# A change to a kernel

A Trainium2 kernel in Tile. Each change is traced through the code before it is run; then its result is given, and at the end why.

## The inputs

From the reference program:

~~~python
kernel_name = 'mk_adj_resnorm_d4_adj_256_c5a1b3'
~~~

The reference program's inputs, by name, type and shape:

~~~text
x: float32 [3327, 256]
adj: float32 [3327, 3327]
L0_gnn_W: float32 [256, 512]
L1_gnn_gcn_w: float32 [256, 256]
L1_gnn_gcn_b: float32 [256]
L1_gnn_ln_g: float32 [256]
L1_gnn_ln_b: float32 [256]
L1_gnn_w_in: float32 [256, 1024]
L1_gnn_conv_w: float32 [512, 4]
L1_gnn_conv_b: float32 [512]
L1_gnn_w_xp: float32 [512, 48]
L1_gnn_w_dt: float32 [16, 512]
L1_gnn_b_dt: float32 [512]
L1_gnn_A_log: float32 [512, 16]
L1_gnn_D_skip: float32 [512]
L1_gnn_w_out: float32 [512, 256]
L2_gnn_W: float32 [256, 256]
L2_gnn_attn_src: float32 [1, 256]
L2_gnn_attn_dst: float32 [1, 256]
L3_gnn_W1: float32 [64, 256]
L3_gnn_W2: float32 [64, 64]
L3_gnn_W3: float32 [64, 256]
L3_gnn_U1: float32 [2, 256, 256]
L3_gnn_U2: float32 [2, 256, 256]
L3_gnn_ln_g: float32 [256]
L3_gnn_ln_b: float32 [256]
~~~

## The kernel

This version passes the check below. Parts that the changes do not touch are left out, as marked.

~~~python
import math
from contextlib import ExitStack
import concourse.bass as bass
import concourse.tile as tile
from concourse import mybir
from concourse.masks import make_identity
from concourse._compat import with_exitstack
F32 = mybir.dt.float32
BF16 = mybir.dt.bfloat16
I32 = mybir.dt.int32
AF = mybir.ActivationFunctionType
ALU = mybir.AluOpType
AX = mybir.AxisListType
PSUM = bass.MemoryType.PSUM
P = 128
D = 256
EPS = 1e-5
JH = 13
JC = 9
JS = 6
WC = 384
DI = 512
NG = DI // P
DS = 16
DTR = 16
DA = 64
TOP_P = 0.9
NEG = -1e30
LN15 = math.log(1.5)
SEG = 104
RP0, RPT = 6, 7
TIES = 16
UNDER = 24.0
KC = 416
@with_exitstack
def gnn_kernel(ctx: ExitStack, tc: tile.TileContext, n: int, a: dict, out: bass.AP):
    nc = tc.nc
    nt = -(-n // P)
    npad = nt * P
    consts = ctx.enter_context(tc.tile_pool(name="consts", bufs=1))
    keep = ctx.enter_context(tc.tile_pool(name="keep", bufs=1))
    small = ctx.enter_context(tc.tile_pool(name="small", bufs=4))
    ident = consts.tile([P, P], F32, name="ident")
    make_identity(nc, ident)
    eps_t = consts.tile([P, 1], F32, name="eps_t")
    nc.vector.memset(eps_t, EPS)
    rdeg = consts.tile([P, nt], F32, name="rdeg")
    X = keep.tile([P, nt, D], F32, name="X")
    def load(pool, name):
        t = pool.tile(list(a[name].shape), F32, name=name)
        nc.sync.dma_start(t, a[name])
        return t
    def load_row(pool, name):
        src = a[name]
        t = pool.tile([P, D], F32, name=name)
        nc.sync.dma_start(t, bass.AP(tensor=src.tensor, offset=src.offset, ap=[[0, P], [1, D]]))
        return t
    def rstd_of(dst, var):
        std = small.tile([P, var.shape[1]], F32, name="std")
        nc.scalar.activation(std, var, AF.Sqrt, bias=eps_t)
        nc.vector.reciprocal(dst, std)
    def stats(mv, y):
        st = small.tile([P, 6], F32, name="bnst")
        nc.vector.bn_stats(st, y)
        nc.vector.bn_aggr(mv, st)
    def standardize(dst, y, mean, rstd):
        nc.vector.tensor_scalar(dst, y, mean, rstd, op0=ALU.subtract, op1=ALU.mult)
    def layernorm(dst, y):
        mv = small.tile([P, 2], F32, name="mv")
        stats(mv, y)
        rs = small.tile([P, 1], F32, name="rs")
        rstd_of(rs, mv[:, 1:2])
        standardize(dst, y, mv[:, 0:1], rs)
    def transposed(pool, psum, src, name):
        pt = psum.tile([P, D // P, P], F32, name="ps")
        for k in range(D // P):
            nc.tensor.transpose(pt[:, k, :], src[:, k * P:(k + 1) * P], ident)
        t = pool.tile([P, D // P, P], F32, name=name)
        nc.scalar.copy(t, pt)
        return t
    def aggregate(atp, psum, it, rhs, cols, jh=JH):
        acc = psum.tile([P, cols], F32, name="acc")
        for j0 in range(0, nt, jh):
            m = min(jh, nt - j0)
            at = atp.tile([P, jh, P], F32, name="at")
            nc.sync.dma_start(at[:, :m, :], a["adjT"][it][:, j0:j0 + m, :])
            for j in range(m):
                nc.tensor.matmul(acc, at[:, j, :], rhs[:, j0 + j, :],
                                 start=(j0 + j == 0), stop=(j0 + j == nt - 1))
        return acc
    def attend(pool, psum, w, rhs):
        acc = psum.tile([P, D], F32, name="acc")
        for j0 in range(0, nt, 4):
            m = min(4, nt - j0)
            pt = psum.tile([P, 4, P], F32, name="ps")
            for j in range(m):
                nc.tensor.transpose(pt[:, j, :], w[:, (j0 + j) * P:(j0 + j + 1) * P], ident)
            wt = pool.tile([P, 4, P], F32, name="wt", bufs=3)
            nc.scalar.copy(wt[:, :m, :], pt[:, :m, :])
            for j in range(m):
                nc.tensor.matmul(acc, wt[:, j, :], rhs[:, j0 + j, :],
                                 start=(j0 + j == 0), stop=(j0 + j == nt - 1))
        return acc
    with tc.tile_pool(name="l01", bufs=1) as xpool:
        X0 = xpool.tile([P, nt, D], F32, name="X0")
        with tc.tile_pool(name="l0", bufs=1) as pool, tc.tile_pool(name="l0w", bufs=2) as work, \
                tc.tile_pool(name="l0at", bufs=4) as atp, \
                tc.tile_pool(name="l0p", bufs=2, space=PSUM) as psum:
            xa = pool.tile([P, nt, D + 1], F32, name="xa")
# ... lines 110 to 112 left out
            for it in range(nt):
                xt = work.tile([P, D // P, P], F32, name="xt")
                nc.sync.dma_start(xt, a["xT"][:, :, it * P:(it + 1) * P])
                acc = aggregate(atp, psum, it, xa, D + 1)
                deg = small.tile([P, 1], F32, name="deg")
                nc.vector.tensor_scalar_add(deg, acc[:, D:D + 1], 1.0)
                nc.vector.reciprocal(rdeg[:, it:it + 1], deg)
                m = work.tile([P, D], F32, name="m")
                nc.vector.tensor_scalar_mul(m, acc[:, :D], rdeg[:, it:it + 1])
                mt = transposed(work, psum, m, "mt")
                po = psum.tile([P, D], F32, name="po")
                for k in range(4):
                    nc.tensor.matmul(po, xt[:, k, :] if k < 2 else mt[:, k - 2, :], w0[:, k, :],
                                     start=(k == 0), stop=(k == 3))
                y = work.tile([P, D], F32, name="y")
                nc.vector.tensor_add(y, po, xa[:, it, :D])
                layernorm(X0[:, it, :], y)
        with tc.tile_pool(name="l1b", bufs=1) as wpool, tc.tile_pool(name="l1aw", bufs=2) as cwork, \
                tc.tile_pool(name="l1at", bufs=3) as atp, tc.tile_pool(name="l1c", bufs=2) as ch, \
                tc.tile_pool(name="l1t", bufs=4) as tmp, tc.tile_pool(name="l1s", bufs=3) as work, \
                tc.tile_pool(name="l1p", bufs=2, space=PSUM) as psum, \
                tc.tile_pool(name="l1q", bufs=1, space=PSUM) as cpsum, \
                tc.tile_pool(name="l1y", bufs=1, space=PSUM) as ypsum:
            gw = load(wpool, "gcn_w")
            gb = wpool.tile([1, D], F32, name="gcn_b")
            nc.sync.dma_start(gb, bass.AP(tensor=a["gcn_b"].tensor, offset=a["gcn_b"].offset, ap=[[0, 1], [1, D]]))
            one = wpool.tile([1, P], F32, name="one")
            nc.vector.memset(one, 1.0)
            def by_channel(name):
                t = wpool.tile([P, D // P], F32, name=name)
                nc.sync.dma_start(t, bass.AP(tensor=a[name].tensor, offset=a[name].offset, ap=[[1, P], [P, D // P]]))
                return t
            g1, b1 = by_channel("ln1_g"), by_channel("ln1_b")
            w_in, conv_w, conv_b, w_xp, w_dt, b_dt, d_skip, w_out, A = (
                load(wpool, x) for x in
                ("w_in", "conv_w", "conv_b", "w_xp", "w_dt", "b_dt", "D_skip", "w_out", "A_log"))
            nc.scalar.activation(A, A, AF.Exp)
            nc.vector.tensor_scalar_mul(A, A, -1.0)
            carry = wpool.tile([P, DS, NG], F32, name="carry")
            nc.vector.memset(carry, 0.0)
            last = wpool.tile([P, NG, 3], F32, name="last")
            nc.vector.memset(last, 0.0)
            R = DTR + 2 * DS
            nch = -(-npad // WC)
            hTs = {}
            def scratch(name):
                return tmp.tile([P, NG, 3 + WC], F32, name="t")
            def convolve():
                for it in range(nt):
                    c, i = divmod(it * P, WC)
                    if i == 0:
                        hTs[c] = ch.tile([P, D // P, WC], F32, name="hT")
                    acc = cpsum.tile([P, D], F32, name="acc")
                    for j in range(nt):
                        if j % JC == 0:
                            m = min(JC, nt - j)
                            at = atp.tile([P, JC, P], F32, name="at")
                            nc.sync.dma_start(at[:, :m, :], a["adjT"][it][:, j:j + m, :])
                        nc.tensor.matmul(acc, at[:, j % JC, :], X0[:, j, :], start=(j == 0), stop=(j == nt - 1))
                        if j % JS == JS - 1:
                            yield it
                    m = cwork.tile([P, D], F32, name="m")
                    nc.scalar.copy(m, acc)
                    mt = transposed(cwork, cpsum, m, "mt")
                    po = cpsum.tile([P, D], F32, name="acc")
                    for k in range(2):
                        nc.tensor.matmul(po, mt[:, k, :], gw[:, k, :], start=(k == 0), stop=False)
                    nc.tensor.matmul(po, one, gb, start=False, stop=True)
                    h = cwork.tile([P, D], F32, name="h")
                    nc.scalar.activation(h, po, AF.Relu)
                    mv = small.tile([P, 2], F32, name="mv")
                    stats(mv, h)
                    rs = small.tile([P, 1], F32, name="rs")
                    rstd_of(rs, mv[:, 1:2])
                    standardize(h, h, mv[:, 0:1], rs)
                    pt = cpsum.tile([P, D // P, P], F32, name="ps")
                    for k in range(2):
                        nc.tensor.transpose(pt[:, k, :], h[:, k * P:(k + 1) * P], ident)
                        nc.scalar.activation(hTs[c][:, k, i:i + P], pt[:, k, :], AF.Identity,
                                             scale=g1[:, k:k + 1], bias=b1[:, k:k + 1])
                    yield it + 1
            stream = convolve()
            done = 0
            def pump(steps=1, tiles=0):
                nonlocal done
                while steps > 0 or done < min(tiles, nt):
                    t = next(stream, None)
                    if t is None:
                        return
                    done, steps = t, steps - 1
            def project(c, g, w):
                ps = psum.tile([P, WC], F32, name="ps")
                for k in range(2):
                    nc.tensor.matmul(ps[:, :w], w_in[:, k, g * P:(g + 1) * P], hTs[c][:, k, :w],
                                     start=(k == 0), stop=(k == 1))
                return ps[:, :w]
            def head(c):
                w = min(WC, npad - c * WC)
                xc = scratch("xc")
                nc.vector.tensor_copy(xc[:, :, :3], last)
                u = ch.tile([P, NG, WC], F32, name="u")[:, :, :w]
                for g in range(NG):
                    nc.scalar.copy(xc[:, g, 3:3 + w], project(c, g, w))
                    ug = u[:, g, :]
                    nc.vector.tensor_scalar(ug, xc[:, g, 0:w], conv_w[:, g, 0:1], conv_b[:, g:g + 1],
                                            op0=ALU.mult, op1=ALU.add)
                    for k in range(1, 4):
                        nc.vector.scalar_tensor_tensor(ug, xc[:, g, k:k + w], conv_w[:, g, k:k + 1], ug,
                                                       op0=ALU.mult, op1=ALU.add)
                nc.vector.tensor_copy(last, xc[:, :, w:w + 3])
                nc.scalar.activation(u, u, AF.Silu)
                ps = psum.tile([P, WC], F32, name="ps")
                for g in range(NG):
                    nc.tensor.matmul(ps[:R, :w], w_xp[:, g, :], u[:, g, :],
                                     start=(g == 0), stop=(g == NG - 1))
                dbc = ch.tile([R, WC], F32, name="dbc")
                nc.scalar.copy(dbc[:, :w], ps[:R, :w])
                dt = ch.tile([P, NG, WC], F32, name="dt")[:, :, :w]
                e, e1 = scratch("e")[:, :, :w], scratch("e1")[:, :, :w]
                for g in range(NG):
                    ps = psum.tile([P, WC], F32, name="ps")
                    nc.tensor.matmul(ps[:, :w], w_dt[:, g * P:(g + 1) * P], dbc[:DTR, :w],
                                     start=True, stop=True)
                    nc.scalar.activation(dt[:, g, :], ps[:, :w], AF.Identity, bias=b_dt[:, g:g + 1])
                    nc.scalar.activation(e[:, g, :], ps[:, :w], AF.Abs, bias=b_dt[:, g:g + 1])
                nc.scalar.activation(e, e, AF.Exp, scale=-1.0)
                nc.vector.tensor_scalar_add(e1, e, 1.0)
                nc.vector.scalar_tensor_tensor(e, e1, 1.0, e, op0=ALU.subtract, op1=ALU.subtract)
                nc.scalar.activation(e1, e1, AF.Ln)
                nc.vector.tensor_sub(e1, e1, e)
                nc.vector.scalar_tensor_tensor(dt, dt, 0.0, e1, op0=ALU.max, op1=ALU.add)
                du = ch.tile([P, NG, WC], F32, name="du")[:, :, :w]
                nc.vector.tensor_mul(du, dt, u)
                return u, dbc, dt, du
            def scan(dbc, dt, du, s, ys):
                w = dt.shape[2]
                bc = []
                for r in (DTR + s, DTR + DS + s):
                    ps = psum.tile([P, WC], F32, name="ps")
                    nc.tensor.matmul(ps[:, :w], ident[:R, r:r + 1].to_broadcast([R, P]), dbc[:, :w],
                                     start=True, stop=True)
                    row = work.tile([P, 1, WC], F32, name="row", bufs=4)
                    nc.scalar.copy(row[:, 0, :w], ps[:, :w])
                    bc.append(row[:, :, :w].to_broadcast([P, NG, w]))
                dA = work.tile([P, NG, WC], F32, name="dA", bufs=2)[:, :, :w]
                for g in range(NG):
                    nc.scalar.activation(dA[:, g, :], dt[:, g, :], AF.Exp, scale=A[:, g, s:s + 1])
                h = work.tile([P, NG, WC], F32, name="h")[:, :, :w]
                nc.vector.tensor_mul(h, du, bc[0])
                for g in range(NG):
                    nc.vector.tensor_tensor_scan(h[:, g, :], dA[:, g, :], h[:, g, :], initial=carry[:, s, g:g + 1],
                                                 op0=ALU.mult, op1=ALU.add)
                nc.vector.tensor_copy(carry[:, s, :], h[:, :, w - 1])
                nc.vector.tensor_mul(h, h, bc[1])
                for g in range(NG):
                    nc.tensor.matmul(ys[g][:, :w], ident, h[:, g, :], start=(s == 0), stop=(s == DS - 1))
            def tail(c, u, ys):
                w = u.shape[2]
                sz, y = scratch("sz")[:, :, :w], scratch("y")[:, :, :w]
                for g in range(NG):
                    nc.scalar.activation(sz[:, g, :], project(c, NG + g, w), AF.Silu)
                for g in range(NG):
                    nc.vector.scalar_tensor_tensor(y[:, g, :], u[:, g, :], d_skip[:, g:g + 1], ys[g][:, :w],
                                                   op0=ALU.mult, op1=ALU.add)
                nc.vector.tensor_mul(y, y, sz)
                nt_c = w // P
                xo = cwork.tile([P, WC // P, D], F32, name="xo")
                mv = small.tile([P, WC // P, 2], F32, name="mvc")
                for i in range(nt_c):
                    po = psum.tile([P, WC], F32, name="ps")[:, :D]
                    for g in range(NG):
                        nc.tensor.matmul(po, y[:, g, i * P:(i + 1) * P], w_out[:, g, :],
                                         start=(g == 0), stop=(g == NG - 1))
                    nc.vector.tensor_add(xo[:, i, :], X0[:, c * WC // P + i, :], po)
                    stats(mv[:, i, :], xo[:, i, :])
                rs = small.tile([P, WC // P], F32, name="rsc")
                rstd_of(rs[:, :nt_c], mv[:, :nt_c, 1])
                for i in range(nt_c):
                    nc.gpsimd.tensor_scalar(X[:, c * WC // P + i, :], xo[:, i, :], mv[:, i, 0:1], rs[:, i:i + 1],
                                            op0=ALU.subtract, op1=ALU.mult)
            tw = WC // P
            pump(tiles=tw + 1)
            nxt = head(0)
            for c in range(nch):
                u, dbc, dt, du = nxt
                ys = [ypsum.tile([P, WC], F32, name=f"y{g}") for g in range(NG)]
                for s in range(DS):
                    scan(dbc, dt, du, s, ys)
                    pump()
                    if s == 9 and c + 1 < nch:
                        pump(tiles=(c + 2) * tw)
                        nxt = head(c + 1)
                tail(c, u, ys)
    with tc.tile_pool(name="l2", bufs=1) as pool, tc.tile_pool(name="l2w", bufs=2) as work, \
            tc.tile_pool(name="l2p", bufs=3, space=PSUM) as psum:
        wg = load(pool, "gat_w")
        asr, ads = (load_row(pool, x) for x in ("attn_src", "attn_dst"))
        H = pool.tile([P, nt, D], F32, name="H")
        col = pool.tile([P, nt, 2], F32, name="col")
        src = pool.tile([P, npad], F32, name="src")
        mv_all = pool.tile([P, nt, 2], F32, name="mv_all")
        rs_all = pool.tile([P, nt], F32, name="rs_all")
        for it in range(nt):
            xt = transposed(work, psum, X[:, it, :], "xt")
            po = psum.tile([P, D], F32, name="acc")
            for k in range(2):
                nc.tensor.matmul(po, xt[:, k, :], wg[:, k, :], start=(k == 0), stop=(k == 1))
            nc.scalar.copy(H[:, it, :], po)
            for k, v in enumerate((asr, ads)):
                scr = work.tile([P, D], F32, name="scr")
                nc.vector.scalar_tensor_tensor(scr, H[:, it, :], 1.0, v, op0=ALU.mult, op1=ALU.mult,
                                               accum_out=col[:, it, k:k + 1])
        for j0 in range(0, nt, 4):
            m = min(4, nt - j0)
            pt = psum.tile([P, 4, P], F32, name="ps")
            for j in range(m):
                nc.tensor.transpose(pt[:, j, :], col[:, j0 + j, 0:1].to_broadcast([P, P]), ident)
            nc.scalar.copy(src[:, j0 * P:(j0 + m) * P], pt[:, :m, :].rearrange("p a b -> p (a b)"))
        for it in range(nt):
            ad = work.tile([P, n], F32, name="ad")
            nc.sync.dma_start(ad, a["adj"][it * P:(it + 1) * P, :])
            s = work.tile([P, npad], F32, name="s", bufs=3)
            if npad > n:
                nc.vector.memset(s[:, n:], 0.0)
            sn = s[:, :n]
            nc.scalar.activation(sn, src[:, :n], AF.Identity, bias=col[:, it, 1:2])
            nc.vector.scalar_tensor_tensor(sn, sn, 0.2, sn, op0=ALU.mult, op1=ALU.max)
            nc.vector.scalar_tensor_tensor(sn, ad, 0.0, sn, op0=ALU.is_gt, op1=ALU.mult)
            neg = small.tile([P, 1], F32, name="neg")
            nc.vector.reduce_max(neg, sn, axis=AX.X)
            nc.vector.tensor_scalar_mul(neg, neg, -1.0)
            nc.scalar.activation(sn, sn, AF.Exp, bias=neg)
            den = small.tile([P, 1], F32, name="den")
            nc.vector.scalar_tensor_tensor(sn, ad, 0.0, sn, op0=ALU.is_gt, op1=ALU.mult, accum_out=den)
            nc.vector.tensor_scalar_add(den, den, 1e-8)
            nc.vector.reciprocal(den, den)
            acc = attend(work, psum, s, H)
            o = work.tile([P, D], F32, name="o")
            nc.vector.tensor_scalar_mul(o, acc, den)
            ex = work.tile([P, D], F32, name="ex")
            nc.vector.tensor_scalar_min(ex, o, 0.0)
            nc.scalar.activation(ex, ex, AF.Exp)
            nc.vector.scalar_tensor_tensor(o, o, 0.0, X[:, it, :], op0=ALU.max, op1=ALU.add)
            nc.vector.scalar_tensor_tensor(X[:, it, :], ex, -1.0, o, op0=ALU.add, op1=ALU.add)
            stats(mv_all[:, it, :], X[:, it, :])
        rstd_of(rs_all, mv_all[:, :, 1])
        for it in range(nt):
            standardize(X[:, it, :], X[:, it, :], mv_all[:, it, 0:1], rs_all[:, it:it + 1])
    with tc.tile_pool(name="l3", bufs=1) as pool, tc.tile_pool(name="l3s", bufs=4) as sm:
        w1, u1, u2 = (load(pool, x) for x in ("W1", "U1", "U2"))
        w2 = pool.tile([DA, 2 * DA], F32, name="w2")
        w3 = pool.tile([P, 2, 2 * DA], F32, name="w3")
# ... lines 365 to 369 left out
        pw = pool.tile([P, 23], F32, name="pw")
        for k in range(23):
            nc.vector.memset(pw[:, k:k + 1], 2.0 ** -(k + 1))
        ones = pool.tile([P, 8 * RPT], F32, name="ones")
        nc.vector.memset(ones, 1.0)
        count = pool.tile([P, TIES], F32, name="count")
        for k in range(TIES):
            nc.vector.memset(count[:, k:k + 1], k)
        valid = pool.tile([P, 1], F32, name="valid")
        if npad > n:
            nc.vector.reduce_sum(valid, ident[:, P - (npad - n):], axis=AX.X)
            nc.vector.tensor_scalar(valid, valid, -1.0, 1.0, op0=ALU.mult, op1=ALU.add)
        else:
            nc.vector.memset(valid, 1.0)
        Xa = pool.tile([P, nt, D], F32, name="Xa")
        Xf = pool.tile([P, nt, D], F32, name="Xf")
        nseg = npad // SEG
        def keys(work, psum, xs):
            kT = pool.tile([2 * DA, half], F32, name="kT")
            for it in range(nt):
                xt = transposed(work, psum, xs[:, it, :], "xt")
                pk = psum.tile([2 * DA, P], F32, name="ps")
                for k in range(2):
                    nc.tensor.matmul(pk, w3[:, k, :], xt[:, k, :], start=(k == 0), stop=(k == 1))
                a, j = (0, it) if it * P < half else (DA, it - half // P)
                nc.scalar.copy(kT[a:a + DA, j * P:(j + 1) * P], pk[a:a + DA, :])
            return kT
        def query(work, psum, xs, it):
            xt = transposed(work, psum, xs[:, it, :], "xt")
            p1 = psum.tile([DA, P], F32, name="ps")
            for k in range(2):
                nc.tensor.matmul(p1, w1[:, k, :], xt[:, k, :], start=(k == 0), stop=(k == 1))
            q1 = work.tile([DA, P], F32, name="q1")
            nc.scalar.copy(q1, p1)
            p2 = psum.tile([2 * DA, P], F32, name="ps")
            nc.tensor.matmul(p2, w2, q1, start=True, stop=True)
            q = work.tile([2 * DA, P], F32, name="q")
            nc.scalar.copy(q, p2)
            return q
        def logits(work, psum, xs, kT, it, bufs):
            q = query(work, psum, xs, it)
            e = work.tile([P, npad], F32, name="e", bufs=bufs)
            if npad > n:
                nc.gpsimd.memset(e[:, n:], NEG)
            for c0 in range(0, half, KC):
                for a in (0, DA):
                    c = c0 + (half if a else 0)
                    w = min(KC, n - c)
                    pl = psum.tile([P, 512], F32, name="ps")
                    nc.tensor.matmul(pl[:, :w], q[a:a + DA, :], kT[a:a + DA, c0:c0 + w], start=True, stop=True)
                    nc.scalar.copy(e[:, c:c + w], pl[:, :w])
            return e
        def segment_tops(work, z):
            cand = work.tile([P, nseg * 8], F32, name="cand")
            for s in range(nseg):
                nc.vector.max(cand[:, s * 8:(s + 1) * 8], z[:, s * SEG:(s + 1) * SEG])
            return cand
        def ranked(work, cand, rounds):
            top = work.tile([P, 8 * RPT], F32, name="top")
            for r in range(rounds):
                nc.vector.max(top[:, r * 8:(r + 1) * 8], cand)
                if r + 1 < rounds:
                    nc.vector.match_replace(cand, top[:, r * 8:(r + 1) * 8], cand, NEG)
            return top
        def exponentials(e, mx, total):
            neg = sm.tile([P, 1], F32, name="neg")
            nc.vector.tensor_scalar(neg, mx, -1.0, LN15, op0=ALU.mult, op1=ALU.add)
            nc.scalar.activation(e, e, AF.Exp, bias=neg, accum_out=total)
            return neg
        def crossing(work, v, top, k, base, lim):
            cs = work.tile([P, 8 * RPT], F32, name="cs")
            nc.vector.tensor_tensor_scan(cs[:, :k], ones[:, :k], top[:, :k], initial=base, op0=ALU.mult, op1=ALU.add)
            vs = work.tile([P, 8 * RPT], F32, name="vs")
            nc.vector.scalar_tensor_tensor(vs[:, :k], cs[:, :k], lim, top[:, :k], op0=ALU.is_ge, op1=ALU.mult)
            nc.vector.reduce_max(v, vs[:, :k], axis=AX.X)
            return cs
        def limit(total):
            lim = sm.tile([P, 1], F32, name="lim")
            nc.vector.tensor_scalar_mul(lim, total, TOP_P)
            return lim
        def search_short(work, e, total, v, kept):
            top = ranked(work, segment_tops(work, e), RP0)
            k = 8 * RP0
            neg = exponentials(e, top[:, 0:1], total)
            nc.scalar.activation(top[:, :k], top[:, :k], AF.Exp, bias=neg)
            crossing(work, v, top, k, 0.0, limit(total))
            nc.vector.scalar_tensor_tensor(e, e, v, e, op0=ALU.is_ge, op1=ALU.mult, accum_out=kept)
        def search_long(work, e, total, v, kept):
            m8 = sm.tile([P, 8], F32, name="m8")
            nc.vector.max(m8, e)
            hneg = sm.tile([P, 1], F32, name="hneg")
            nc.vector.tensor_scalar(hneg, m8[:, 0:1], -0.5, LN15 / 2, op0=ALU.mult, op1=ALU.add)
            junk = work.tile([P, npad], BF16, name="ajunk", bufs=1)
            root = sm.tile([P, 1], F32, name="root")
            nc.scalar.activation(junk, e, AF.Exp, bias=hneg, scale=0.5, accum_out=root)
            exponentials(e, m8[:, 0:1], total)
            lim = limit(total)
            def t1(name):
                return sm.tile([P, 1], F32, name=name)
# ... lines 469 to 472 left out
            z = work.tile([P, npad], F32, name="z", bufs=1)
            djunk = work.tile([P, npad], BF16, name="djunk", bufs=1)
            def over(c, m):
                nc.vector.scalar_tensor_tensor(djunk, e, c, e, op0=ALU.is_ge, op1=ALU.mult, accum_out=m)
            m1, m2, sg = t1("m1"), t1("m2"), t1("sg")
            nc.scalar.activation(junk, e, AF.Sign, bias=c1, scale=-1.0, accum_out=sg)
            over(c1, m1)
            rc = t1("rc")
            nc.vector.reciprocal(rc, c1)
            na, k1 = t1("na"), t1("k1")
            nc.vector.tensor_scalar(na, m1, lim, rc, op0=ALU.subtract, op1=ALU.mult)
            nc.vector.tensor_scalar(k1, sg, -0.5, npad / 2, op0=ALU.mult, op1=ALU.add)
            den, nu, p, q = t1("den"), t1("nu"), t1("p"), t1("q")
            nc.vector.tensor_scalar(den, k1, 0.5, UNDER, op0=ALU.mult, op1=ALU.add)
# ... lines 487 to 517 left out
            r, rep = t1("r"), sm.tile([P, TIES], F32, name="rep")
# ... lines 519 to 526 left out
        def normalizer(kept, total):
            rt = sm.tile([P, 1], F32, name="rt")
            nc.vector.reciprocal(rt, total)
            f = sm.tile([P, 1], F32, name="f")
            nc.vector.tensor_scalar(f, kept, rt, 1e-12, op0=ALU.mult, op1=ALU.max)
            nc.vector.reciprocal(f, f)
            nc.vector.tensor_mul(f, f, rt)
            return f
        def attention(work, psum, dst, xs, e, total, kept):
            f = normalizer(kept, total)
            acc = attend(work, psum, e, xs)
            nc.scalar.mul(dst, acc, f)
        def top_p(work, e, total):
            lim = limit(total)
            junk = work.tile([P, n], BF16, name="junk", bufs=1)
            c = sm.tile([P, 1], F32, name="c")
            nc.vector.memset(c, 2.0 ** -7)
            d = sm.tile([P, 1], F32, name="d")
            mass = sm.tile([P, 1], F32, name="mass")
            def over():
                nc.vector.scalar_tensor_tensor(junk, e, c, e, op0=ALU.is_ge, op1=ALU.mult, accum_out=mass)
# ... lines 548 to 552 left out
            bits = sm.tile([P, 23], F32, name="bits")
# ... lines 554 to 560 left out
            ties = sm.tile([P, 1], F32, name="ties")
# ... lines 562 to 565 left out
            r = work.tile([P, n], F32, name="rank", bufs=1)
# ... lines 567 to 569 left out
            kept = sm.tile([P, 1], F32, name="kept")
            nc.vector.scalar_tensor_tensor(e, e, 1.0, r, op0=ALU.mult, op1=ALU.mult, accum_out=kept)
            return kept
        def attention_any(work, psum, dst, xs, kT, it):
            e = logits(work, psum, xs, kT, it, 1)
            m8 = sm.tile([P, 8], F32, name="m8")
            nc.vector.max(m8, e)
            total = sm.tile([P, 1], F32, name="total")
            exponentials(e, m8[:, 0:1], total)
            kept = top_p(work, e[:, :n], total)
            f = normalizer(kept, total)
            acc = attend(work, psum, e, xs)
            nc.scalar.mul(dst, acc, f)
        def diffuse(work, atp, psum, dst, xs, it):
            acc = aggregate(atp, psum, it, xs, D, 9)
            t = work.tile([P, D], F32, name="t")
            nc.vector.tensor_add(t, acc, xs[:, it, :])
            nc.vector.tensor_scalar_mul(dst, t, rdeg[:, it:it + 1])
        def finish(work, psum, it, xf2, xa2):
            pz = psum.tile([P, D], F32, name="acc")
# ... lines 590 to 593 left out
            h = work.tile([P, D], F32, name="h")
# ... lines 595 to 602 left out
        def unresolved(psum, tot_all, v_all, kept_all):
            tol = 4e-6
            a = sm.tile([P, nt], F32, name="fa", bufs=1)
            f1 = sm.tile([P, nt], F32, name="f1", bufs=1)
            f2 = sm.tile([P, nt], F32, name="f2", bufs=1)
# ... lines 608 to 614 left out
            pf = psum.tile([1, nt], F32, name="ps")
            nc.tensor.matmul(pf, ones[:, 0:1], f1, start=True, stop=True)
            fl = pool.tile([1, nt + 1], I32, name="fl")
            nc.vector.tensor_copy(fl[:, :nt], pf)
            s = sm.tile([1, 1], F32, name="fs", bufs=1)
# ... lines 620 to 622 left out
        def sums(name):
            return pool.tile([P, nt], F32, name=name)
        def one_pass(xs, search, step):
            tot_all, v_all, kept_all = sums("tot_all"), sums("v_all"), sums("kept_all")
            with tc.tile_pool(name="l3w", bufs=2) as work, tc.tile_pool(name="l3at", bufs=3) as atp, \
                    tc.tile_pool(name="l3p", bufs=3, space=PSUM) as psum:
                kT = keys(work, psum, xs)
                def ahead(it):
                    e = logits(work, psum, xs, kT, it, 3)
                    search(work, e, tot_all[:, it:it + 1], v_all[:, it:it + 1], kept_all[:, it:it + 1])
                    return e
# ... lines 634 to 641 left out
            with tc.If(bad > 0):
                for it in range(nt):
                    b = nc.values_load(fl[0:1, it:it + 1])
                    with tc.If(b > 0):
                        with tc.tile_pool(name="l3w", bufs=2) as work, tc.tile_pool(name="l3at", bufs=2) as atp, \
                                tc.tile_pool(name="l3p", bufs=3, space=PSUM) as psum:
                            step(it, work, psum, atp, lambda dst: attention_any(work, psum, dst, xs, kT, it), again=True)
        def first(it, work, psum, atp, attend_to, again=False):
            attend_to(Xa[:, it, :])
            if not again:
                diffuse(work, atp, psum, Xf[:, it, :], X, it)
        def second(it, work, psum, atp, attend_to, again=False):
            xa2 = work.tile([P, D], F32, name="xa2")
            attend_to(xa2)
            xf2 = work.tile([P, D], F32, name="xf2")
            diffuse(work, atp, psum, xf2, Xf, it)
            finish(work, psum, it, xf2, xa2)
        one_pass(X, search_short, first)
        one_pass(Xa, search_long, second)
def kernel(**inputs):
# ... lines 662 to 666 left out
    nt = -(-n // P)
    npad = nt * P
    def rows(w):
        return w.reshape(w.shape[0] // P, P, *w.shape[1:]).swapaxes(0, 1)
    x = np.pad(i["x"], ((0, npad - n), (0, 0)))
# ... lines 672 to 705 left out
    aps = {
        k: nc.dram_tensor(f"in_{k}", v.shape, mybir.dt.from_np(v.dtype), kind="ExternalInput").ap()
        for k, v in arrays.items()
    }
    out = nc.dram_tensor("out", (n, D), F32, kind="ExternalOutput").ap()
# ... lines 711 to 715 left out
~~~

## The check

Each version is built for the chip and then run in the instruction-level simulator with its race detector on. The run must end, and the outputs must be finite and agree with the reference within bounds. A version can fail by a data race, a semaphore race, a deadlock, NaN or inf, wrong values, a read of memory that it has not written, or a refusal by the build. The simulator fills memory that was never written with NaN and refuses most reads of bytes that still belong to an earlier tile. Tile gives a tile its slot at its first write; tiles of one tag take their slots in the order in which the code first writes them, while other ready work may be reordered; a deadlock over slots is found when the kernel is built.

## Change 1, to the kernel above

~~~diff
--- before.py
+++ after.py
@@ -17,8 +17,7 @@
 EPS = 1e-5
 JH = 13
 JC = 9
-JS = 6
-WC = 384
+WC = 512
 DI = 512
 NG = DI // P
 DS = 16
@@ -127,10 +126,10 @@
                 y = work.tile([P, D], F32, name="y")
                 nc.vector.tensor_add(y, po, xa[:, it, :D])
                 layernorm(X0[:, it, :], y)
-        with tc.tile_pool(name="l1b", bufs=1) as wpool, tc.tile_pool(name="l1aw", bufs=2) as cwork, \
-                tc.tile_pool(name="l1at", bufs=3) as atp, tc.tile_pool(name="l1c", bufs=2) as ch, \
-                tc.tile_pool(name="l1t", bufs=4) as tmp, tc.tile_pool(name="l1s", bufs=3) as work, \
-                tc.tile_pool(name="l1p", bufs=2, space=PSUM) as psum, \
+        with tc.tile_pool(name="l1b", bufs=1) as wpool, tc.tile_pool(name="l1aw", bufs=1) as cwork, \
+                tc.tile_pool(name="l1at", bufs=2) as atp, tc.tile_pool(name="l1c", bufs=2) as ch, \
+                tc.tile_pool(name="l1t", bufs=2) as tmp, tc.tile_pool(name="l1s", bufs=2) as work, \
+                tc.tile_pool(name="l1p", bufs=3, space=PSUM) as psum, \
                 tc.tile_pool(name="l1q", bufs=1, space=PSUM) as cpsum, \
                 tc.tile_pool(name="l1y", bufs=1, space=PSUM) as ypsum:
             gw = load(wpool, "gcn_w")
@@ -154,43 +153,55 @@
             nc.vector.memset(last, 0.0)
             R = DTR + 2 * DS
             nch = -(-npad // WC)
-            hTs = {}
-            def scratch(name):
+            tw = WC // P
+            hTs, us, szs = {}, {}, {}
+            def scratch():
                 return tmp.tile([P, NG, 3 + WC], F32, name="t")
             def convolve():
+                rest = None
                 for it in range(nt):
-                    c, i = divmod(it * P, WC)
-                    if i == 0:
-                        hTs[c] = ch.tile([P, D // P, WC], F32, name="hT")
-                    acc = cpsum.tile([P, D], F32, name="acc")
+                    cb = cpsum.tile([P, 2, D], F32, name="cb")
+                    acc, tp = cb[:, 0, :], cb[:, 1, :]
                     for j in range(nt):
                         if j % JC == 0:
                             m = min(JC, nt - j)
                             at = atp.tile([P, JC, P], F32, name="at")
                             nc.sync.dma_start(at[:, :m, :], a["adjT"][it][:, j:j + m, :])
                         nc.tensor.matmul(acc, at[:, j % JC, :], X0[:, j, :], start=(j == 0), stop=(j == nt - 1))
-                        if j % JS == JS - 1:
+                        if j % JC == JC - 1:
+                            if rest is not None:
+                                rest()
+                                rest = None
                             yield it
                     m = cwork.tile([P, D], F32, name="m")
                     nc.scalar.copy(m, acc)
-                    mt = transposed(cwork, cpsum, m, "mt")
-                    po = cpsum.tile([P, D], F32, name="acc")
+                    yield it
                     for k in range(2):
-                        nc.tensor.matmul(po, mt[:, k, :], gw[:, k, :], start=(k == 0), stop=False)
-                    nc.tensor.matmul(po, one, gb, start=False, stop=True)
+                        nc.tensor.transpose(tp[:, k * P:(k + 1) * P], m[:, k * P:(k + 1) * P], ident)
+                    mt = cwork.tile([P, D], F32, name="mt")
+                    nc.scalar.copy(mt, tp)
+                    for k in range(2):
+                        nc.tensor.matmul(acc, mt[:, k * P:(k + 1) * P], gw[:, k, :], start=(k == 0), stop=False)
+                    nc.tensor.matmul(acc, one, gb, start=False, stop=True)
                     h = cwork.tile([P, D], F32, name="h")
-                    nc.scalar.activation(h, po, AF.Relu)
+                    nc.scalar.activation(h, acc, AF.Relu)
                     mv = small.tile([P, 2], F32, name="mv")
                     stats(mv, h)
                     rs = small.tile([P, 1], F32, name="rs")
                     rstd_of(rs, mv[:, 1:2])
                     standardize(h, h, mv[:, 0:1], rs)
-                    pt = cpsum.tile([P, D // P, P], F32, name="ps")
-                    for k in range(2):
-                        nc.tensor.transpose(pt[:, k, :], h[:, k * P:(k + 1) * P], ident)
-                        nc.scalar.activation(hTs[c][:, k, i:i + P], pt[:, k, :], AF.Identity,
-                                             scale=g1[:, k:k + 1], bias=b1[:, k:k + 1])
-                    yield it + 1
+                    def rest(it=it, h=h):
+                        c, i = divmod(it * P, WC)
+                        if i == 0:
+                            hTs[c] = ch.tile([P, D // P, WC], F32, name="hT")
+                        pt = psum.tile([P, WC], F32, name="ps")
+                        for k in range(2):
+                            nc.tensor.transpose(pt[:, k * P:(k + 1) * P], h[:, k * P:(k + 1) * P], ident)
+                            nc.scalar.activation(hTs[c][:, k, i:i + P], pt[:, k * P:(k + 1) * P], AF.Identity,
+                                                 scale=g1[:, k:k + 1], bias=b1[:, k:k + 1])
+                    yield it
+                rest()
+                yield nt
             stream = convolve()
             done = 0
             def pump(steps=1, tiles=0):
@@ -208,9 +219,9 @@
                 return ps[:, :w]
             def head(c):
                 w = min(WC, npad - c * WC)
-                xc = scratch("xc")
+                xc = scratch()
                 nc.vector.tensor_copy(xc[:, :, :3], last)
-                u = ch.tile([P, NG, WC], F32, name="u")[:, :, :w]
+                u = us[c] = ch.tile([P, NG, WC], F32, name="u")[:, :, :w]
                 for g in range(NG):
                     nc.scalar.copy(xc[:, g, 3:3 + w], project(c, g, w))
                     ug = u[:, g, :]
@@ -219,90 +230,129 @@
                     for k in range(1, 4):
                         nc.vector.scalar_tensor_tensor(ug, xc[:, g, k:k + w], conv_w[:, g, k:k + 1], ug,
                                                        op0=ALU.mult, op1=ALU.add)
+                    yield None
                 nc.vector.tensor_copy(last, xc[:, :, w:w + 3])
                 nc.scalar.activation(u, u, AF.Silu)
+                yield None
                 ps = psum.tile([P, WC], F32, name="ps")
                 for g in range(NG):
                     nc.tensor.matmul(ps[:R, :w], w_xp[:, g, :], u[:, g, :],
                                      start=(g == 0), stop=(g == NG - 1))
                 dbc = ch.tile([R, WC], F32, name="dbc")
                 nc.scalar.copy(dbc[:, :w], ps[:R, :w])
-                dt = ch.tile([P, NG, WC], F32, name="dt")[:, :, :w]
-                e, e1 = scratch("e")[:, :, :w], scratch("e1")[:, :, :w]
+                yield None
+                e, e1 = scratch()[:, :, :w], scratch()[:, :, :w]
+                v = ch.tile([P, NG, WC], F32, name="v", bufs=1)[:, :, :w]
                 for g in range(NG):
                     ps = psum.tile([P, WC], F32, name="ps")
                     nc.tensor.matmul(ps[:, :w], w_dt[:, g * P:(g + 1) * P], dbc[:DTR, :w],
                                      start=True, stop=True)
-                    nc.scalar.activation(dt[:, g, :], ps[:, :w], AF.Identity, bias=b_dt[:, g:g + 1])
+                    nc.scalar.activation(v[:, g, :], ps[:, :w], AF.Identity, bias=b_dt[:, g:g + 1])
                     nc.scalar.activation(e[:, g, :], ps[:, :w], AF.Abs, bias=b_dt[:, g:g + 1])
+                yield None
                 nc.scalar.activation(e, e, AF.Exp, scale=-1.0)
                 nc.vector.tensor_scalar_add(e1, e, 1.0)
                 nc.vector.scalar_tensor_tensor(e, e1, 1.0, e, op0=ALU.subtract, op1=ALU.subtract)
                 nc.scalar.activation(e1, e1, AF.Ln)
+                yield None
                 nc.vector.tensor_sub(e1, e1, e)
-                nc.vector.scalar_tensor_tensor(dt, dt, 0.0, e1, op0=ALU.max, op1=ALU.add)
-                du = ch.tile([P, NG, WC], F32, name="du")[:, :, :w]
-                nc.vector.tensor_mul(du, dt, u)
-                return u, dbc, dt, du
-            def scan(dbc, dt, du, s, ys):
+                dt = ch.tile([P, NG, WC], F32, name="dt", bufs=1)[:, :, :w]
+                nc.vector.scalar_tensor_tensor(dt, v, 0.0, e1, op0=ALU.max, op1=ALU.add)
+                nc.vector.tensor_mul(v, dt, u)
+                yield dbc, dt, v
+            def gate_input(c):
+                w = us[c].shape[2]
+                sz = szs[c] = ch.tile([P, NG, WC], F32, name="sz", bufs=1)[:, :, :w]
+                for g in range(NG):
+                    nc.scalar.activation(sz[:, g, :], project(c, NG + g, w), AF.Silu)
+            def rows(x, s):
+                dbc, dt, du = x
                 w = dt.shape[2]
                 bc = []
                 for r in (DTR + s, DTR + DS + s):
                     ps = psum.tile([P, WC], F32, name="ps")
                     nc.tensor.matmul(ps[:, :w], ident[:R, r:r + 1].to_broadcast([R, P]), dbc[:, :w],
                                      start=True, stop=True)
-                    row = work.tile([P, 1, WC], F32, name="row", bufs=4)
+                    row = work.tile([P, 1, WC], F32, name="row", bufs=3)
                     nc.scalar.copy(row[:, 0, :w], ps[:, :w])
                     bc.append(row[:, :, :w].to_broadcast([P, NG, w]))
-                dA = work.tile([P, NG, WC], F32, name="dA", bufs=2)[:, :, :w]
+                dA = work.tile([P, NG, WC], F32, name="dA")[:, :, :w]
                 for g in range(NG):
                     nc.scalar.activation(dA[:, g, :], dt[:, g, :], AF.Exp, scale=A[:, g, s:s + 1])
+                return bc, dA
+            def scan(x, s, bc, dA):
+                du = x[2]
+                w = du.shape[2]
+                db = work.tile([P, NG, WC], F32, name="db", bufs=1)[:, :, :w]
+                nc.vector.tensor_mul(db, du, bc[0])
                 h = work.tile([P, NG, WC], F32, name="h")[:, :, :w]
-                nc.vector.tensor_mul(h, du, bc[0])
                 for g in range(NG):
-                    nc.vector.tensor_tensor_scan(h[:, g, :], dA[:, g, :], h[:, g, :], initial=carry[:, s, g:g + 1],
+                    nc.vector.tensor_tensor_scan(h[:, g, :], dA[:, g, :], db[:, g, :], initial=carry[:, s, g:g + 1],
                                                  op0=ALU.mult, op1=ALU.add)
                 nc.vector.tensor_copy(carry[:, s, :], h[:, :, w - 1])
                 nc.vector.tensor_mul(h, h, bc[1])
+                return h
+            def gate(c, ys):
+                u = us[c]
+                w = u.shape[2]
                 for g in range(NG):
-                    nc.tensor.matmul(ys[g][:, :w], ident, h[:, g, :], start=(s == 0), stop=(s == DS - 1))
-            def tail(c, u, ys):
-                w = u.shape[2]
-                sz, y = scratch("sz")[:, :, :w], scratch("y")[:, :, :w]
-                for g in range(NG):
-                    nc.scalar.activation(sz[:, g, :], project(c, NG + g, w), AF.Silu)
-                for g in range(NG):
-                    nc.vector.scalar_tensor_tensor(y[:, g, :], u[:, g, :], d_skip[:, g:g + 1], ys[g][:, :w],
+                    nc.vector.scalar_tensor_tensor(u[:, g, :], u[:, g, :], d_skip[:, g:g + 1], ys[g][:, :w],
                                                    op0=ALU.mult, op1=ALU.add)
-                nc.vector.tensor_mul(y, y, sz)
-                nt_c = w // P
-                xo = cwork.tile([P, WC // P, D], F32, name="xo")
-                mv = small.tile([P, WC // P, 2], F32, name="mvc")
-                for i in range(nt_c):
+                nc.vector.tensor_mul(u, u, szs[c])
+            def back(c):
+                u = us[c]
+                m = u.shape[2] // P
+                mv = small.tile([P, tw, 2], F32, name="mvc")
+                for i in range(m):
+                    it = c * tw + i
                     po = psum.tile([P, WC], F32, name="ps")[:, :D]
                     for g in range(NG):
-                        nc.tensor.matmul(po, y[:, g, i * P:(i + 1) * P], w_out[:, g, :],
+                        nc.tensor.matmul(po, u[:, g, i * P:(i + 1) * P], w_out[:, g, :],
                                          start=(g == 0), stop=(g == NG - 1))
-                    nc.vector.tensor_add(xo[:, i, :], X0[:, c * WC // P + i, :], po)
-                    stats(mv[:, i, :], xo[:, i, :])
-                rs = small.tile([P, WC // P], F32, name="rsc")
-                rstd_of(rs[:, :nt_c], mv[:, :nt_c, 1])
-                for i in range(nt_c):
-                    nc.gpsimd.tensor_scalar(X[:, c * WC // P + i, :], xo[:, i, :], mv[:, i, 0:1], rs[:, i:i + 1],
+                    nc.vector.tensor_add(X[:, it, :], X0[:, it, :], po)
+                    stats(mv[:, i, :], X[:, it, :])
+                rs = small.tile([P, tw], F32, name="rsc")
+                rstd_of(rs[:, :m], mv[:, :m, 1])
+                for i in range(m):
+                    it = c * tw + i
+                    nc.gpsimd.tensor_scalar(X[:, it, :], X[:, it, :], mv[:, i, 0:1], rs[:, i:i + 1],
                                             op0=ALU.subtract, op1=ALU.mult)
-            tw = WC // P
-            pump(tiles=tw + 1)
-            nxt = head(0)
+            pump(tiles=tw)
+            x = None
+            for x in head(0):
+                pump()
+            pump(tiles=tw + 2)
+            nxt = rows(x, 0)
+            ys = None
             for c in range(nch):
-                u, dbc, dt, du = nxt
-                ys = [ypsum.tile([P, WC], F32, name=f"y{g}") for g in range(NG)]
+                w = us[c].shape[2]
+                ahead = None
                 for s in range(DS):
-                    scan(dbc, dt, du, s, ys)
+                    cur = nxt
+                    if s + 1 < DS:
+                        nxt = rows(x, s + 1)
+                    h = scan(x, s, *cur)
+                    if s == 0 and c:
+                        gate(c - 1, ys)
+                    if s == 0:
+                        ys = [ypsum.tile([P, WC], F32, name=f"y{g}") for g in range(NG)]
+                    for g in range(NG):
+                        nc.tensor.matmul(ys[g][:, :w], ident, h[:, g, :], start=(s == 0), stop=(s == DS - 1))
+                    if s == 0 and c:
+                        back(c - 1)
                     pump()
-                    if s == 9 and c + 1 < nch:
-                        pump(tiles=(c + 2) * tw)
-                        nxt = head(c + 1)
-                tail(c, u, ys)
+                    if s == DS - 10:
+                        gate_input(c)
+                    if s >= DS - 9 and c + 1 < nch:
+                        if ahead is None:
+                            pump(steps=0, tiles=(c + 2) * tw)
+                            ahead = head(c + 1)
+                        y = next(ahead)
+                if c + 1 < nch:
+                    x = y
+                    nxt = rows(x, 0)
+            gate(nch - 1, ys)
+            back(nch - 1)
     with tc.tile_pool(name="l2", bufs=1) as pool, tc.tile_pool(name="l2w", bufs=2) as work, \
             tc.tile_pool(name="l2p", bufs=3, space=PSUM) as psum:
         wg = load(pool, "gat_w")
~~~

### Trace

1. The diff in order.
 - Constants: `JS` goes and `WC` becomes 512.
 - Pools: `l1aw` 2→1, `l1at` 3→2, `l1t` 4→2, `l1s` 3→2, PSUM `l1p` 2→3.
 - `convolve`: one PSUM tile `cb` holds `acc` and `tp`. The last transpose moves into a deferred `rest()`, which takes its PSUM from tag `ps`.
 - `head` becomes a generator. `u` is kept in `us`. Tag `v` (bufs=1) serves as both pre-activation and `du`, and `dt` has bufs=1.
 - `gate_input` fills `sz` (bufs=1).
 - `scan` is split into `rows` (tags `ps`, `row` with bufs=3, `dA`) and `scan` (tags `db` with bufs=1, `h`).
 - `tail` is split into `gate`, in place on `u`, and `back`, in place on `X`.
 - The driver loop interleaves all of these.

2. Sizes. The line that sets `n` is not printed. `nseg = npad // SEG` with SEG=104 and `half // P` suggest npad = 3328 and nt = 26, so nch = 7. Even npad = 1664 would give 4 chunks, so the branch `c + 1 < nch` is taken.

3. Does SBUF still fit? In bytes per partition at nt = 26:
 - consts, keep, small and X0: about 55456
 - `l1b`: about 19488
 - `l1aw`: 3072
 - `l1at`: 9216
 - `l1c`: 8192 + 16384 + 4096 + 3·8192 = 53248
 - `l1t`: about 16512
 - `l1s`: 6144 + 16384 + 8192 + 16384 = 47104

 The sum is about 204096. The Trainium skill, SBUF page, gives about 208 KiB usable, which is 212992. The old layout sums to about 208832, so this one is smaller. Space closes.

4. PSUM: `ps` takes 3 banks, `cb` [P,2,256] fp32 takes one 2 KiB bank, and `y0`..`y3` take 4. That is exactly 8. A 512-wide fp32 output fills one bank, which is legal.

5. Does sharing a bank between `acc` and `tp` break accumulation? The Trainium skill, PSUM page, says a starting matmul clears the written-bits of the whole bank. The transposes into `tp` read `m`, which is copied from `acc` after its stop, so no group is open then. The second `acc` group needs `mt`, which is copied from `tp`. The data chain orders them, and the next `cb` waits for the Relu read. Closed.

6. `rest` and `done`: `rest()` for tile it-1 runs at j = 8 of tile it, just before `yield it`, so done = it means tiles below it are in `hT`. The final `rest()` precedes `yield nt`. For `head(0)`, `pump(tiles=4)` stops at done = 4, with tiles 0..3 written. The names and values hold.

7. Tag `t` with 2 slots: `xc`, `e`, `e1`. `e1` needs the slot of `xc`, whose last read is `tensor_copy(last, ...)`, earlier in code. The next `xc` needs the slot of `e`, last read by `tensor_sub`. No cycle.

8. Tag `row` with 3 slots, while `rows(x, s + 1)` runs before `scan(x, s)`. The order is B_s, C_s, B_{s+1}, C_{s+1}. C_{s+1} waits for B_s, which is read by `tensor_mul(db, du, bc[0])` in scan s. That multiply needs only B_s, `du` and `db`, none of which depends on C_{s+1}. It resolves, although a `ps` slot is held meanwhile.

9. Tag `dt`, bufs=1. `dt` of chunk c is last read by `rows(x, 15)`, called at s = 14. The next `dt` is first written in the ninth section of `head`, reached at s = 15. The readers come first in code.

10. Tag `v`, bufs=1: is the same true? Count the yields of `head`:
 - one per g, giving 1..4
 - after Silu, 5
 - after `dbc`, 6
 - after the `w_dt` loop that writes `v`, 7
 - after Ln, 8
 - the result, 9

 The driver calls `next(ahead)` for `s >= DS - 9`, so s = 7 gives section 1, s = 13 gives section 7 and s = 15 gives section 9. Thus `nc.scalar.activation(v[:, g, :], ...)` for chunk c+1 is written after scan 13. However, `yield dbc, dt, v` makes `v` of chunk c the `du` that `nc.vector.tensor_mul(db, du, bc[0])` reads in scans 14 and 15, later in code. With one slot, the new `v` cannot get its slot until scan 15 of chunk c has read the old one.

11. Can scans 14 and 15 be reordered ahead of that blocked write? Scan 14 can: its rows were made at s = 13 before section 7. Scan 15 needs `rows(x, 15)`, called at s = 14, after section 7. Those rows each take a `ps` tile first written by a matmul.
 - Section 7 takes four `ps` tiles, g = 0..3. Each is read by the Identity activation into `v` and by Abs into `e`.
 - The Identity read is blocked, so g = 0, 1 and 2 fill all three slots and none is released. The g = 3 matmul waits.
 - Tiles of one tag are first written in code order, so the `ps` tiles of `rows(x, 15)` stand behind g = 3.

12. The cycle for c = 0: `v`(chunk 1) waits for scan 15's read of `v`(chunk 0). Scan 15 waits for its row B. Row B waits for a `ps` slot behind the four `w_dt` tiles. Those tiles wait for the Identity activation into `v`(chunk 1). Other ready work breaks no link: even writing `e` by Abs would not release `ps`. The first chunk does not escape, since `head(0)` has allocated `v` and its scans still run at s = 14 and 15.

13. Remaining places.
 - `u` has 2 slots: `u`(c+1) at s = 7 follows `back(c-1)` at s = 0.
 - `sz`: `gate(c-1)` at s = 0 precedes `gate_input(c)` at s = 6.
 - `ys`: `gate(c-1)` is written before the new `y` tiles.
 - `nc.gpsimd.tensor_scalar` touches only `X`, `mv` and `rs` in SBUF, so no PSUM operand reaches GpSimd.
 - `back` writes `X` before its statistics read it.

 Each closes.

14. Weighing: only the single `v` slot stays open. It is met at the first chunk boundary on every schedule, because both the slot release and the tag order are fixed by the code. The build would be expected to find a deadlock over slots before any value is computed.

Verdict before the run: it deadlocks (chance of passing: 5 in 100).

### Result

The version deadlocked.

~~~text
DeadlockException: Deadlock detected!
Tile v_2803 (needed by I-2806, InstActivation from kernel.py::250) is waiting for a slot of tag 'v' (without tag= or offset=, a tile's tag is its name) of pool 'l1c' (bufs=1); all of that tag's slots are held by v_2066.
Tile ps_2816 (needed by I-2817, InstMatmult from kernel.py::248) is waiting for a slot of tag 'ps' (without tag= or offset=, a tile's tag is its name) of pool 'l1p' (bufs=3); all of that tag's slots are held by ps_2804, ps_2808, ps_2812.
Tile cb_3189 (needed by I-3192, InstMatmult from kernel.py::170) is waiting for a slot of tag 'cb' (without tag= or offset=, a tile's tag is its name) of pool 'l1q' (bufs=1); all of that tag's slots are held by cb_3027.
Tile at_3286 (needed by I-3287, InstDMACopy from kernel.py::169) is waiting for a slot of tag 'at' (without tag= or offset=, a tile's tag is its name) of pool 'l1at' (bufs=2); all of that tag's slots are held by at_3190, at_3232.
Tile h_3152 (needed by I-3153, InstActivation from kernel.py::187) is waiting for a slot of tag 'h' (without tag= or offset=, a tile's tag is its name) of pool 'l1aw' (bufs=1); all of that tag's slots are held by h_2990.
If the tiles on a line above must be live at the same time, raise bufs= for their tag or give some of them another tag.
  line 761, in kernel: with tile.TileContext(nc) as tc:
~~~

## Trying a fix

Steps 10 to 12 found it: v_2803 waits for the slot of v_2066, and ps_2816 for ps_2804, ps_2808 and ps_2812. Section 7 of `head(c + 1)` must follow scan 15. Starting at `s = 10` leaves sections 7 to 9 for after the loop, without new space.

~~~diff
--- before.py
+++ after.py
@@ -344,11 +344,11 @@
                     if s == DS - 10:
                         gate_input(c)
-                    if s >= DS - 9 and c + 1 < nch:
+                    if s >= DS - 6 and c + 1 < nch:
                         if ahead is None:
                             pump(steps=0, tiles=(c + 2) * tw)
                             ahead = head(c + 1)
-                        y = next(ahead)
+                        next(ahead)
                 if c + 1 < nch:
-                    x = y
+                    *_, x = ahead
                     nxt = rows(x, 0)
             gate(nch - 1, ys)
~~~

Scans 10 to 15 drive sections 1 to 6, and the unpacking drives 7 to 9 and keeps the last result. Every read of the old `v` and `dt` now precedes its replacement. The convolution still starts a new `hT` at s = 9, after `gate_input` at s = 6 has read the old one, and the other `hT` slot waits for `head(c + 1)`. Tile sizes are unchanged. A numerical or build fault hidden by the deadlock remains the main risk. Chance of passing: 88 in 100.

The patched version passed the check.

The pass confirms that the three changed lines together remove the deadlock; they were not tested separately, and the patched version was not run on a chip. The patch cures the fault and gives up writing sections 7 to 9 among the scans. "Section 7 of `head(c + 1)` must follow scan 15" is stricter than the cycle asks: by the trace's own argument it is enough that section 7 is written after `rows(x, 15)`, whose `ps` tiles then stand ahead of it. Such a start was not tried. The forecast's s = 9 for a new `hT` rests on nt = 26, a guess from partly left-out lines. Giving `v` `bufs=2` instead would need 8192 more bytes.

## Why change 1 failed

The deciding rule, that tiles of one tag are first written in code order, comes from the stated check: a blocked writer can hold another tag's slots against the reader that would unblock it. The original kernel computed a whole `head` in one call, wrote `du` under its own tag and gave pool `l1c` `bufs=2`, so the next chunk's tile did not wait for the current one.

On a chip. The build stops while the instructions are being ordered, so no program exists and nothing reaches a chip.

The trace in hindsight. Steps 10 to 12 decided it, and they hold.

Recounted: nine sections from s = 7 to s = 15 in the failing version; SBUF terms sum to 204096; PSUM 3 + 1 + 4 = 8 banks. Step 2's npad = 3328 is a guess from partly left-out lines, and step 3's total rests on it; the finding needs only a second chunk.

The patched version keeps all tags and slot counts and passed, which settles the space, bank-sharing, `row` and `sz` doubts for this check. It moves all of `head(c + 1)` later, and with it the first writes of the next `u`, `dbc`, `dt` and `t` tiles, so for those its pass speaks only of the later start. The trace named no second fault.

To carry over. When a computation is split into sections interleaved with the loop that consumes its previous result, check for each tag whose slots may all be held, as with a single slot, that the next first write comes after the last read of the tile it replaces in code order. If it does not, check whether that reader needs slots of another tag queued behind the blocked write, or anything else that waits for that write.
